# A change to a kernel

A Trainium2 kernel in raw Bass. Each change is traced through the code before it is run; then its result is given, and at the end why.

## The inputs

From the reference program:

~~~python
kernel_name = 'mk_flamingo_gated_d1_seqx_r4_635fb9'
~~~

The reference program's inputs, by name, type and shape:

~~~text
x: float32 [32, 128, 512]
ctx_512: float32 [32, 128, 128]
g_xattn: float32 [1]
g_ffn: float32 [1]
L0_xattn_Wq: float32 [2048, 512]
L0_xattn_w_kc_q: float32 [16, 128, 384]
L0_xattn_w_kc_kv: float32 [16, 128, 128]
L0_xattn_W_qr: float32 [16, 384, 64]
L0_xattn_W_kr: float32 [16, 128, 64]
L0_xattn_Wo: float32 [512, 2048]
L0_ffn_router: float32 [512, 8]
L0_ffn_w_up_gate: float32 [8, 512, 704]
L0_ffn_w_down: float32 [8, 352, 512]
L0_ffn_shared_w_up_gate: float32 [512, 2816]
L0_ffn_shared_w_down: float32 [1408, 512]
~~~

## The kernel

This version passes the check below. Parts that the changes do not touch are left out, as marked.

~~~python
from contextlib import ExitStack
import concourse.bass as bass
from concourse import mybir
F32 = mybir.dt.float32
BF16 = mybir.dt.bfloat16
I32 = mybir.dt.int32
F16 = mybir.dt.float16
ALU = mybir.AluOpType
ACT = mybir.ActivationFunctionType
AX = mybir.AxisListType
P = 128
NB = 32
S = 128
D = 512
KT = D // P
H = 16
R = 64
DQ = 384
NPAIR = H // 2
UPB = 4
NU = NB * UPB
# ... lines 22 to 25 left out
E = 8
I = 352
# ... lines 28 to 33 left out
IW = [P, P, I - 2 * P]
# ... lines 35 to 37 left out
NS = E * TPX
IP = IT * P
TOKEN_MID = NB * S // 2
HI, LO = 0, 1
PASSES = ((HI, HI), (HI, LO), (LO, HI))
FIRST_STEP, LOOP_STEP, LOOPS, LAST_STEP = -24, 16, 5, 135
FFN_FIRST = 98
BODY = 16
def build(nc, x, kv_t, kv_n, gates, Wq, w_qk, W_qr, W_kr, w_kv, Wo_t, router, tables, ident, w_shared, w_expert,
          route_const, token_ids, out):
    ctx = ExitStack()
    with ctx:
        def sem(name):
            return ctx.enter_context(nc.semaphore(name))
# ... lines 52 to 56 left out
        def words(n):
            at = taken[0]
            taken[0] += (n + 7) // 8 * 8
            assert taken[0] <= ARENA, taken[0]
            return arena[:, at:at + n]
        def halves(region):
            return region.bitcast(BF16)
        ident_sb = words(P)
# ... lines 65 to 67 left out
        tanh_sb = words(2)
# ... lines 69 to 82 left out
        M_w = halves(M_region).rearrange("p (l h n) -> p l h n", l=2, h=H)
        BM_region = arena[:, bm_at:taken[0]]
        k_region = words(2 * NPAIR * 512)
# ... lines 86 to 90 left out
        kT = [halves(k_region[:, g * 2048:(g + 1) * 2048]).rearrange("p (l m n) -> p l m n", l=2, m=NPAIR)
              for g in range(2)]
        xT1_region = words(2 * KT * 256)
        xT1 = [halves(xT1_region[:, g * 1024:(g + 1) * 1024]).rearrange("p (l t n) -> p l t n", l=2, t=KT)
               for g in range(2)]
        kvT_region = words(2 * 256)
        kvT = [halves(kvT_region[:, g * 256:(g + 1) * 256]).rearrange("p (l n) -> p l n", l=2) for g in range(2)]
        kvN_region = words(2 * 256)
        kvN = [halves(kvN_region[:, g * 256:(g + 1) * 256]).rearrange("p (l b n) -> p l b n", l=2, b=2)
               for g in range(2)]
        kvT_raw = words(512).rearrange("p (r n) -> p r n", r=2)
        kvN_raw = words(256).rearrange("p (b n) -> p b n", b=2)
        rope_a = words(256)
        rope_b = words(256)
# ... lines 105 to 120 stand in the diff
        xn2_rows = [halves(words(D)).rearrange("p (l n) -> p l n", l=2) for _ in range(2)]
        stats = words(4 * 6).rearrange("p (c n) -> p c n", c=4)
        mean = words(4)
# ... lines 124 to 126 left out
        rstd = words(4)
        newton = words(4)
        work_region = arena[:, work_at:taken[0]]
        stage = words(2 * H * (D // 2 + 32))
        wqk_sb = stage[:, 0:3 * H * P].rearrange("p (t h k) -> p t h k", t=3, h=H)
        wqr_sb = stage[:, 3 * H * P:3 * H * (P + R)].rearrange("p (t h r) -> p t h r", t=3, h=H)
# ... lines 133 to 139 stand in the diff
        assert factor_at + 4 * (D + P) <= taken[0]
        mf_w = halves(arena[:, factor_at:factor_at + 4 * (D + P)]).rearrange("p (s l n) -> p s l n", s=4, l=2)
        wsh_raw = wo_wkv[:, 0:3 * PIECE].rearrange("p (s n) -> p s n", s=3)
        wsh = [halves(stage[:, i * SLICE:(i + 1) * SLICE]).rearrange("p (l n) -> p l n", l=2) for i in range(6)]
        wsh += [halves(k_region[:, i * SLICE:(i + 1) * SLICE]).rearrange("p (l n) -> p l n", l=2) for i in range(5)]
        wx = [halves(BM_region[:, i * XW:(i + 1) * XW]).rearrange("p (l n) -> p l n", l=2) for i in range(2)]
# ... lines 146 to 149 left out
        def reuse(n, r=1):
            at = used[r]
            used[r] += n
            assert used[r] <= spare[r].shape[1], (used, spare[r].shape)
            return spare[r][:, at:at + n]
# ... lines 155 to 180 left out
        score_bank = [bank("score0"), bank("score1")]
        t_bank = bank("t_bank")
        c_bank = bank("c_bank")
        o_bank = [bank("o0"), bank("o1")]
        p_bank = bank("p_bank")
# ... lines 186 to 192 stand in the diff
        xd_bank = [o_bank[0], o_bank[1]]
        x1_d = nc.dram_tensor("x1_d", [NB, S, D], F32, kind="Internal").ap()
        xn2_d = nc.dram_tensor("xn2_d", [NB * S, 2 * D], BF16, kind="Internal").ap()
        y_d = nc.dram_tensor("y_d", [8, S, D], F32, kind="Internal").ap()
        xrow_d = nc.dram_tensor("xrow_d", [E * CAP, D], F32, kind="Internal").ap()
# ... lines 198 to 208 left out
        xln_in, kvt_in, kvn_in = sem("xln_in"), sem("kvt_in"), sem("kvn_in")
        xres_in = [sem("xres_in0"), sem("xres_in1")]
        x1_out = [sem("x1_out0"), sem("x1_out1")]
# ... lines 212 to 218 stand in the diff
        l2_mm, l2_up, xn2_lo = sem("l2_mm"), sem("l2_up"), sem("xn2_lo")
        xn1_hi, xn1_lo = sem("xn1_hi"), sem("xn1_lo")
        xT1_in = [sem("xT1_in0"), sem("xT1_in1")]
        lg_mm, lg_up, xn2_hi = sem("lg_mm"), sem("lg_up"), sem("xn2_hi")
        stat1, stat2 = sem("stat1"), sem("stat2")
        rsqrt_step, xn1_ready, xn2_ready = sem("rsqrt_step"), sem("xn1_ready"), sem("xn2_ready")
# ... lines 225 to 240 left out
        turn_begun, pad_zero = sem("turn_begun"), sem("pad_zero")
# ... lines 242 to 247 left out
        def wait(eng, s, c, per, it):
            if it is None:
                if c > 0:
                    eng.wait_ge(s, c)
            else:
                assert c > 0
                eng.wait_ge(s, it * per + c)
        def at(c, per, it):
            return c if it is None else it * per + c
# ... lines 257 to 264 left out
        def within(i, n):
            return 0 <= i < n
        def head_of(hg, h):
            return 8 * (hg // 2) + 2 * h + hg % 2
# ... lines 269 to 284 left out
        def attention_over(eng):
            for s, c in ((o_mm, NB), (x1_done, NB), (lg_mm, NB), (lg_up, NB), (xn2_ready, NB), (xn2_lo, NB),
                         (ropeN_step, 6 * NG)):
                eng.wait_ge(s, c)
            for p in range(2):
                for s in (x1_out, xn2_out):
                    eng.wait_ge(s[p], 16 * NB // 2)
        @block.sync
# ... lines 293 to 298 stand in the diff
                        wait(sp, ropeT_step, 5 * g, 10, it)
                        sp.dma_start(kvT_raw, kv_t[at(g, 2, it)]).then_inc(kvt_in, 16)
                if m == 5:
                    g = (k + 11) // 8
                    if within(g, NG):
                        wait(sp, ropeN_step, 6 * g, 12, it)
                        sp.dma_start(kvN_raw, kv_n[at(g, 2, it)]).then_inc(kvn_in, 16)
# ... lines 306 to 312 stand in the diff
                        for s in range(2):
                            wait(sp, xn1_lo, 2 * g + s + 1, 4, it)
                            if it is not None:
                                sp.sem_inc(turn_begun, 1)
                            sp.dma_start_transpose(
                                xT1[g % 2].rearrange("p l t n -> p (l t) n")[:, :, s * S:(s + 1) * S],
                                xn1_rows[s].rearrange("p l n -> p (l n)")).then_inc(xT1_in[g % 2], 16)
                if m == 4:
                    g = k // 8 + 3
                    if within(g, NG) and g > 0:
                        wait(sp, xn1_lo, 2 * g, 4, it)
# ... lines 324 to 334 stand in the diff
                        wait(sp, xn2_lo, b + 1, 4, it)
                        sp.dma_start(xn2_b[at(b, 4, it)],
                                     xn2_rows[b % 2].rearrange("p l n -> p (l n)")).then_inc(xn2_out[b % 2], 16)
# ... lines 338 to 345 stand in the diff
            def load_xs(g, it, parts=range(4)):
                for i in parts:
                    sp.dma_start_transpose(xs[g % 2].rearrange("p l t n -> p (l t) n")[:, :, i * S:(i + 1) * S],
                                           xn2_g[at(g, 2, it), i * S:(i + 1) * S]).then_inc(xs_in[g % 2], 16)
            wo_h = Wo_t.rearrange("(h k) n -> h k n", h=H)
            def load_m(h):
                wait(sp, mf_lo, h - 3, 0, None)
                sp.dma_start(mf_ring[:, h % 4, 0:D], wo_h[h]).then_inc(wo_in[h % 4], 16)
                sp.dma_start(mf_ring[:, h % 4, D:], w_kv[h]).then_inc(wo_in[h % 4], 16)
            def load_wsh(n):
                sp.wait_ge(m_mm, H)
                wait(sp, wsh_lo, n - 2, 0, None)
                sp.dma_start(wsh_raw[:, n % 3, :], w_shared[n // 2, :, (n % 2) * PIECE:(n % 2 + 1) * PIECE])\
                    .then_inc(wsh_in[n % 3], 16)
            def load_wx(n, it):
                wait(sp, wx_lo, n - 1, 8, it)
                sp.dma_start(wx_raw[:, n % 2, :], w_x[at(n // 4, 2, it), n % 4]).then_inc(wx_in[n % 2], 16)
# ... lines 363 to 373 left out
            sp.dma_start(ident_sb, ident).then_inc(table_in, 16)
# ... lines 375 to 394 left out
            sp.wait_ge(scored, NU // 2)
# ... lines 396 to 417 left out
            def expert_step(k, it):
# ... lines 419 to 433 left out
                if within(i, NS):
                    wait(sp, xhl, i + 1, 20, it)
                    if it is not None:
                        sp.sem_inc(turn_begun, 1)
# ... lines 438 to 456 left out
            def shared_step(v, it):
# ... lines 458 to 467 left out
                if v >= 34 and m == 5 and g < 8:
                    wait(sp, y_out, 16 * 4 * (g + 2), 128, it)
                    sp.dma_start(y_sb, x1_t[at(g, 2, it)]).then_inc(y_in, 16)
                if m == 0 and 3 <= g < 7:
                    wait(sp, gu_mm, 11 * g, 22, it)
                    if it is not None:
                        sp.sem_inc(turn_begun, 1)
                    load_xs(g + 1, it)
            def store_out(t, c, it):
                wait(sp, comb_2, c + 1, 8, it)
                sp.dma_start(out[at(t, 8, it)], y_sb[:, t % 4, :]).then_inc(y_out, 16)
# ... lines 479 to 484 left out
        def _(pe):
            def step(k, it):
                m = k % 8
                u = k
                if within(u, NU):
                    b, hg = u // 4, u % 4
                    wait(pe, ct_lo, u + 1, 16, it)
                    if hg == 0:
                        wait(pe, x1_done, b - 1, 4, it)
                        if u == 0:
                            pe.wait_ge(m_lo, H)
# ... lines 496 to 529 stand in the diff
                        for n, (a, w) in enumerate(PASSES):
                            for s in range(2):
                                rows = slice(s * R, (s + 1) * R)
                                mm = pe.matmul(score_bank[s][:, i * S:(i + 1) * S], lhsT=qT[g % 2][rows, a, mp, cols],
                                               rhs=kT[g % 2][rows, w, mp, cols], start=(n == 0), stop=(n == 2))
                    mm.then_inc(scored, 1)
# ... lines 536 to 542 stand in the diff
                        pe.wait_ge(kr_lo, 1)
                    if j == 0:
                        wait(pe, xT1_in[g % 2], 32 * (g // 2 + 1), 32, it)
                    if j == 1:
                        wait(pe, ropeT_step, 5 * (g + 1), 10, it)
                    for half in range(2):
# ... lines 549 to 551 left out
                        if j % 2 == 0:
                            for n in range(3 * KT):
                                t, (a, w) = n // 3, PASSES[n % 3]
                                mm = pe.matmul(o, lhsT=B_w[:, a, t, cols], rhs=xT1[g % 2][:, w, t, :],
                                               start=(n == 0), stop=(n == 3 * KT - 1))
                        else:
                            for n, (a, w) in enumerate(PASSES):
                                mm = pe.matmul(o, lhsT=Kr_w[:, a, cols], rhs=kvT[g % 2][:, w, :],
                                               start=(n == 0), stop=(n == 2))
                    mm.then_inc(pr_mm, 1)
# ... lines 562 to 565 left out
            def misc_free(b, bl, it):
                for s, c, top in ((l2_up, b, NB), (lg_up, bl, NB)):
                    wait(pe, s, min(c, top) if it is None else c, 4, it)
            def misc(k, it):
                m = k % 8
                c = k // 8
                if m in (4, 5):
                    b = 2 * (c - 1) + m - 4
                    if within(b, NB):
                        wait(pe, xn2_ready, b + 1, 4, it)
                        misc_free(b, 2 * (c - 1), it)
                        ln_transposes(xn2[:, b % 2, :], l2_mm)
                if m in (6, 7):
                    b = 2 * (c - 1) + m - 6
                    if within(b, NB):
                        wait(pe, l2_up, b + 1, 4, it)
                        misc_free(2 * c, b, it)
                        for t in range(KT):
                            mm = pe.matmul(m_bank[:, 0:E], lhsT=xT32[:, b % 2, t * P:(t + 1) * P],
                                           rhs=router_sb[:, t * E:(t + 1) * E], start=(t == 0), stop=(t == KT - 1))
                        mm.then_inc(lg_mm, 1)
            def ln_transposes(rows, done):
                for t in range(KT):
                    mm = pe.transpose(m_bank[:, t * P:(t + 1) * P], rows[:, t * P:(t + 1) * P], ident_sb)
                mm.then_inc(done, 1)
            def fuse_m(h):
# ... lines 592 to 596 left out
                for n, (a, w) in enumerate(PASSES):
                    mm = pe.matmul(o_bank[h % 2][:, :], lhsT=mf_w[:, h % 4, a, D:], rhs=mf_w[:, h % 4, w, 0:D],
                                   start=(n == 0), stop=(n == 2))
                mm.then_inc(m_mm, 1)
            for half in range(2):
                for h in range(8):
                    if h % 4 == 0:
                        pe.wait_ge(wa_in[2 * half + h // 4], 32)
                    for t in range(3):
                        mm = pe.matmul(ab_bank[half][:, h * R:(h + 1) * R], lhsT=wqk_sb[:, t, 8 * half + h, :],
# ... lines 607 to 611 left out
            for n in range(8):
# ... lines 613 to 620 left out
                for h in range(8):
                    for i, (a, w) in enumerate(PASSES):
                        mm = pe.matmul(ab_bank[(n + 2) % 4][:, h * R:(h + 1) * R],
# ... lines 624 to 627 left out
            def gate_up(v, it):
# ... lines 629 to 634 left out
                for c in range(2):
                    dst = (gate_bank, up_bank)[c][v % 2]
                    for n in range(3 * KT):
                        t, (a, w) = n // 3, PASSES[n % 3]
                        col = t * 2 * P + c * P
                        mm = pe.matmul(dst[:, :], lhsT=wsh[m][:, a, col:col + P], rhs=xs[g % 2][:, w, t, :],
                                       start=(n == 0), stop=(n == 3 * KT - 1))
                mm.then_inc(gu_mm, 1)
            def down(v, it):
# ... lines 644 to 647 left out
                for t in range(4):
                    for n, (a, w) in enumerate(PASSES):
                        mm = pe.matmul(acc_bank[t][:, :], lhsT=hsh[v % 2][:, a, t * P:(t + 1) * P],
# ... lines 651 to 667 left out
            for v in range(22):
# ... lines 669 to 676 left out
                if v == 14:
                    pe.wait_ge(h_mul, 13)
                    pe.wait_ge(onehots, 8)
                    for n in range(2 * NB):
                        mm = pe.matmul(gate_bank[0][:, 0:NS], lhsT=low_is[:, n // NB, n % NB, :],
                                       rhs=high_is[:, n // NB, n % NB, :], start=(n == 0), stop=(n == 2 * NB - 1))
                    mm.then_inc(slots_mm, 1)
# ... lines 684 to 697 left out
            def expert_gate_up(i, it):
# ... lines 699 to 703 left out
                for c, (banks, done) in enumerate(((gate_bank, xgate_mm), (up_bank, xup_mm))):
                    for n in range(3 * KT):
                        t, (a, w) = n // 3, PASSES[n % 3]
                        col = t * 2 * I + c * I
                        mm = pe.matmul(banks[i % 2][:, 0:I], lhsT=xgT[i % 4][:, a, t, :],
                                       rhs=wx[e % 2][:, w, col:col + I], start=(n == 0), stop=(n == 3 * KT - 1))
                    mm.then_inc(done, 1)
            def expert_down(i, it):
# ... lines 712 to 714 left out
                for j in range(IT):
                    for n, (a, w) in enumerate(PASSES):
                        col = KT * 2 * I + j * D
                        mm = pe.matmul(xd_bank[i % 2][:, :], lhsT=hxT[i % 4][0:IW[j], a, j, :],
                                       rhs=wx[e % 2][0:IW[j], w, col:col + D], start=(j == 0 and n == 0),
                                       stop=(j == IT - 1 and n == 2))
                mm.then_inc(xd_mm, 1)
# ... lines 722 to 732 left out
            for v in range(23, 89):
                shared_step(v)
        @block.scalar
# ... lines 736 to 760 stand in the diff
                        act.copy(M_w[:, HI, h, :], o_bank[h % 2][:, :]).then_inc(m_hi, 1)
                    for h in (2 * (k + 12) + 4, 2 * (k + 12) + 5):
                        if h < H:
                            upper_mf(h)
                c = k // 8
                if m == 2 and within(c + 2, NG):
                    g = c + 2
                    wait(act, xT1_in[(g - 1) % 2], 32 * ((g - 1) // 2 + 1), 32, it)
                    for s in range(2):
                        wait(act, xn1_ready, 2 * g + s + 1, 4, it)
                        act.copy(xn1_rows[s][:, HI, :], x_ln[:, s, :]).then_inc(xn1_hi, 1)
                if m in (4, 5):
                    b = 2 * (c - 1) + m - 4
                    if within(b, NB):
                        wait(act, xn2_ready, b + 1, 4, it)
                        wait(act, xn2_out[b % 2], 16 * (b // 2), 32, it)
                        act.copy(xn2_rows[b % 2][:, HI, :], xn2[:, b % 2, :]).then_inc(xn2_hi, 1)
                        wait(act, l2_mm, b + 1, 4, it)
                        act.copy(xT32[:, b % 2, :], m_bank[:, :]).then_inc(l2_up, 1)
                if m in (6, 7):
                    b = 2 * (c - 1) + m - 6
                    if within(b, NB):
                        wait(act, lg_mm, b + 1, 4, it)
# ... lines 784 to 791 stand in the diff
                act.copy(mf_w[:, h % 4, HI, :], mf_ring[:, h % 4, :]).then_inc(mf_hi, 1)
            def upper_piece(q, it):
                if within(q, 8 * NG):
                    wait(act, pr_mm, q + 1, 16, it)
                    g, j = q // 8, q % 8
                    jp = slice(2 * (j // 2), 2 * (j // 2) + 2)
                    dst = (qT, kT)[j % 2][g % 2]
                    if q == 9:
                        act.wait_ge(b_mm, 4)
                    act.copy(dst[:, HI, jp, :],
                             piece_bank(q)[:, :].rearrange("p (m n) -> p m n", m=2)).then_inc(pr_hi, 1)
            def split_wsh(n):
                act.wait_ge(wsh_in[n % 3], 16 * (n // 3 + 1))
                act.copy(wsh[n // 2][:, HI, (n % 2) * PIECE:(n % 2 + 1) * PIECE], wsh_raw[:, n % 3, :])\
                    .then_inc(wsh_hi, 1)
            def split_wx(n, it):
# ... lines 808 to 811 left out
                act.copy(wx[e % 2][:, HI, r * XPIECE:(r + 1) * XPIECE], wx_raw[:, n % 2, :]).then_inc(wx_hi, 1)
# ... lines 813 to 816 left out
            def upper_wq(h):
                if h % 4 == 0:
                    act.wait_ge(wq_in[h // 4], 16)
                act.copy(Wq_w[h // 8][:, HI, h % 8, :], Wq_sb[:, h, :]).then_inc(wq_hi, 1)
# ... lines 821 to 837 left out
            act.copy(Kr_w[:, HI, :], kr_stage).then_inc(kr_hi, 1)
            act.wait_ge(const_in, 64)
            act.activation(tanh_sb, gate_sb, ACT.Tanh).then_inc(tanh_done, 1)
# ... lines 841 to 851 left out
            for v in range(1, 22):
                if v == 4:
                    act.wait_ge(ranked, 1)
                    act.copy(rt_rank, gate_bank[0][:, 0:N8])
                    act.copy(rt_count, gate_bank[0][:, N8:2 * N8]).then_inc(rank_up, 1)
# ... lines 857 to 861 left out
                if v == 3:
                    act.wait_ge(gap_done, 1)
                    act.activation(rt_exp, rt_gap, ACT.Exp).then_inc(exp_done, 1)
# ... lines 865 to 868 left out
            def expert_step(k, it):
# ... lines 870 to 876 left out
                if within(i, NS):
                    wait(act, xd_mm, i + 1, 20, it)
                    wait(act, xo_out[i % 4], 16 * (i // 4), 80, it)
                    act.copy(xo[:, i % 4, :], xd_bank[i % 2][:, :]).then_inc(xo_up, 1)
# ... lines 881 to 889 left out
        def _(dve):
            def lower(dst, src, hi):
                return dve.tensor_tensor(dst, src, hi, ALU.subtract)
            def step(k, it):
                m = k % 8
                c = k // 8
                g2, g1 = c - 1, c + 2
                def links(*which):
# ... lines 898 to 904 stand in the diff
                links(*((1, 2) if m == 0 else (10, 11)))
                if k % 4 == 3 and within(k // 4, NB):
                    b = k // 4
                    wait(dve, o_mm, b + 1, 4, it)
# ... lines 909 to 932 stand in the diff
                    wait(dve, pr_hi, q + 1, 16, it)
                    g, j = q // 8, q % 8
                    jp = slice(2 * (j // 2), 2 * (j // 2) + 2)
                    dst = (qT, kT)[j % 2][g % 2]
                    lower(dst[:, LO, jp, :], piece_bank(q)[:, :].rearrange("p (m n) -> p m n", m=2),
                          dst[:, HI, jp, :]).then_inc(pr_lo, 1)
                if m == 2 and within(c + 2, NG):
                    for s in range(2):
                        wait(dve, xn1_hi, 2 * (c + 2) + s + 1, 4, it)
                        lower(xn1_rows[s][:, LO, :], x_ln[:, s, :], xn1_rows[s][:, HI, :]).then_inc(xn1_lo, 1)
# ... lines 943 to 945 left out
                if -12 <= k < -4:
                    for h in (2 * (k + 12), 2 * (k + 12) + 1):
                        dve.wait_ge(m_hi, h + 1)
                        lower(M_w[:, LO, h, :], o_bank[h % 2][:, :], M_w[:, HI, h, :]).then_inc(m_lo, 1)
# ... lines 950 to 961 stand in the diff
                v, y, n = var_eps[:, cols], rstd[:, cols], newton[:, cols]
                m_e, m_o, q_e, q_o = (stats[:, cols, f] for f in (1, 4, 2, 5))
                mu, dif = mean[:, cols], mean_dif[:, cols]
                if i == 1:
                    if has2:
                        wait(dve, stat2, 2 * g2 + 2, 4, it)
                    if has1:
                        wait(dve, stat1, 2 * g1 + 2, 4, it)
                    dve.tensor_tensor(mu, m_e, m_o, ALU.add)
                    dve.tensor_tensor(dif, m_e, m_o, ALU.subtract)
                    dve.tensor_tensor(v, q_e, q_o, ALU.add).then_inc(rsqrt_step, 1)
                    return
                wait(dve, rsqrt_step, RSQRT_OPS * g1 + i - 1, 2 * RSQRT_OPS, it)
                if i == 2:
                    dve.tensor_scalar(mu, mu, 0.5, None, ALU.mult)
# ... lines 977 to 990 left out
                elif i % 4 == 0:
                    ins = dve.tensor_scalar(n, n, -0.5, 1.5, ALU.mult, ALU.add)
                else:
                    ins = dve.tensor_tensor(y, y, n, ALU.mult)
                ins.then_inc(rsqrt_step, 1)
            def norms(g2, g1, it):
                if within(g2, NG) or within(g1, NG):
                    wait(dve, rsqrt_step, RSQRT_OPS * (g1 + 1), 2 * RSQRT_OPS, it)
                if within(g1, NG):
                    for s in range(2):
                        dve.tensor_scalar(x_ln[:, s, :], x_ln[:, s, :], mean[:, 2 + s:3 + s],
                                          rstd[:, 2 + s:3 + s], ALU.subtract, ALU.mult).then_inc(xn1_ready, 1)
                if within(g2, NG):
                    for s in range(2):
# ... lines 1005 to 1011 stand in the diff
                lower(A_w[:, LO, 8 * half:8 * half + 8, :].rearrange("p h r -> p (h r)"), ab_bank[half][:, :],
                      A_w[:, HI, 8 * half:8 * half + 8, :].rearrange("p h r -> p (h r)")).then_inc(a_lo, 1)
            def lower_wq(h):
                dve.wait_ge(wq_hi, h + 1)
                lower(Wq_w[h // 8][:, LO, h % 8, :], Wq_sb[:, h, :], Wq_w[h // 8][:, HI, h % 8, :])\
                    .then_inc(wq_lo[0], 1)
            def lower_b(n):
                dve.wait_ge(b_hi, n + 1)
                cols = slice((n // KT) * 512, (n // KT + 1) * 512)
                lower(B_w[:, LO, n % KT, cols], ab_bank[(n + 2) % 4][:, :], B_w[:, HI, n % KT, cols]).then_inc(b_lo, 1)
# ... lines 1022 to 1033 left out
            lower(Kr_w[:, LO, :], kr_stage, Kr_w[:, HI, :]).then_inc(kr_lo, 1)
# ... lines 1035 to 1037 left out
            def hidden(v, it):
                wait(dve, silu_done, v + 1, 22, it)
                dve.tensor_tensor(h32[v % 2], silu[v % 2], up_bank[v % 2][:, :], ALU.mult).then_inc(h_mul, 1)
                wait(dve, h_mul, v + 1, 22, it)
                dve.tensor_copy(hsh[v % 2][:, HI, :], h32[v % 2]).then_inc(h_hi, 1)
                wait(dve, h_hi, v + 1, 22, it)
                lower(hsh[v % 2][:, LO, :], h32[v % 2], hsh[v % 2][:, HI, :]).then_inc(h_lo, 1)
            def add_shared(g, it):
                if g < 7:
                    wait(dve, acc_mm, g + 1, 2, it)
                wait(dve, y_in, 16 * (g + 1 if it is None and g < 2 else g + 3), 32, it)
                for t in range(4):
# ... lines 1050 to 1052 left out
                    dve.scalar_tensor_tensor(out=y_sb[:, t, :], in0=acc_bank[t][:, :], scalar=tanh_sb[:, 1:2],
                                             in1=y_sb[:, t, :], op0=ALU.mult, op1=ALU.add).then_inc(y_done, 1)
            def add_experts(t, it):
# ... lines 1056 to 1061 left out
                for c, done in enumerate((comb_1, comb_2)):
                    dve.scalar_tensor_tensor(out=y_sb[:, i, :], in0=r_sb[:, 2 * i + c, :],
                                             scalar=weight_now[:, 2 * i + c:2 * i + c + 1], in1=y_sb[:, i, :],
                                             op0=ALU.mult, op1=ALU.add).then_inc(done, 1)
# ... lines 1066 to 1140 left out
            def lower_wsh(n):
                dve.wait_ge(wsh_hi, n + 1)
                cols = slice((n % 2) * PIECE, (n % 2 + 1) * PIECE)
                lower(wsh[n // 2][:, LO, cols], wsh_raw[:, n % 3, :], wsh[n // 2][:, HI, cols]).then_inc(wsh_lo, 1)
# ... lines 1145 to 1148 left out
            for v in range(2, 22):
# ... lines 1150 to 1165 left out
                if v == 13:
                    dve.wait_ge(slots_mm, 1)
                    dve.tensor_scalar(slot_tokens, gate_bank[0][:, 0:NS], float(TOKEN_MID), None,
                                      ALU.add).then_inc(slots_up, 1)
            add_shared(1, None)
            def expert_step(k, it):
                if within(k, NS):
                    wait(dve, xsilu, k + 1, 20, it)
                    wait(dve, xup_mm, k + 1, 20, it)
                    dve.tensor_tensor(h32[k % 2][:, 0:I], silu[k % 2][:, 0:I], up_bank[k % 2][:, 0:I],
                                      ALU.mult).then_inc(xmul, 1)
                    wait(dve, xmul, k + 1, 20, it)
                    wait(dve, hxT_in[(k - 2) % 4], 16 * ((k - 2) // 4 + 1), 80, it)
                    dve.tensor_copy(h_rows[k % 2][:, HI, 0:I], h32[k % 2][:, 0:I]).then_inc(xhh, 1)
                    wait(dve, xhh, k + 1, 20, it)
                    lower(h_rows[k % 2][:, LO, 0:I], h32[k % 2][:, 0:I], h_rows[k % 2][:, HI, 0:I]).then_inc(xhl, 1)
# ... lines 1182 to 1199 left out
        def _(pool):
# ... lines 1201 to 1203 left out
            def step(k, it):
                m = k % 8
                c = k // 8
# ... lines 1207 to 1213 stand in the diff
                                       rden[:, u % 4, :].unsqueeze(2).broadcast_to([P, 4, S]),
                                       ALU.mult).then_inc(normed, 1)
                if m in (4, 5):
                    b = 2 * (c - 1) + m - 4
                    if within(b, NB):
                        wait(pool, xn2_hi, b + 1, 4, it)
                        pool.tensor_tensor(xn2_rows[b % 2][:, LO, :], xn2[:, b % 2, :], xn2_rows[b % 2][:, HI, :],
                                           ALU.subtract).then_inc(xn2_lo, 1)
# ... lines 1222 to 1237 left out
                if m == 4 and within((k + 4) // 8, NG):
# ... lines 1239 to 1247 left out
                    link(pool.tensor_tensor(a, kvN_raw, both(2), ALU.mult), 1)
                    link(pool.tensor_tensor(b[:, :, 0:hf], kvN_raw[:, :, hf:P],
                                            tab[:, 3, 0:hf].unsqueeze(1).broadcast_to([P, 2, hf]), ALU.mult), 2)
                    link(pool.tensor_tensor(b[:, :, hf:P], kvN_raw[:, :, 0:hf],
                                            tab[:, 3, hf:P].unsqueeze(1).broadcast_to([P, 2, hf]), ALU.mult), 3)
# ... lines 1253 to 1260 stand in the diff
                                   ALU.subtract).then_inc(mf_lo, 1)
            def lower_wsh(n):
                pool.wait_ge(wsh_hi, n + 1)
                cols = slice((n % 2) * PIECE, (n % 2 + 1) * PIECE)
                pool.tensor_tensor(wsh[n // 2][:, LO, cols], wsh_raw[:, n % 3, :], wsh[n // 2][:, HI, cols],
                                   ALU.subtract).then_inc(wsh_lo, 1)
# ... lines 1267 to 1271 left out
            for h in range(1, H, 2):
                pool.wait_ge(wq_hi, h + 1)
                pool.tensor_tensor(Wq_w[h // 8][:, LO, h % 8, :], Wq_sb[:, h, :], Wq_w[h // 8][:, HI, h % 8, :],
                                   ALU.subtract).then_inc(wq_lo[1], 1)
# ... lines 1276 to 1279 left out
            def wait_first(s, c, per, it, i):
                wait(pool, s, c, per, it)
                if it is not None:
                    pool.tensor_tensor(waited[:, i:i + 1], one, one, ALU.add)
            attention_over(pool)
            def lower_wx(n, it):
                e, cols = n // 4, slice((n % 4) * XPIECE, (n % 4 + 1) * XPIECE)
                wait(pool, wx_hi, n + 1, 8, it)
                pool.tensor_tensor(wx[e % 2][:, LO, cols], wx_raw[:, n % 2, :], wx[e % 2][:, HI, cols],
                                   ALU.subtract).then_inc(wx_lo, 1)
# ... lines 1290 to 1384 left out
~~~

## The check

Each version is built for the chip and then run in the instruction-level simulator with its race detector on. The run must end, and the outputs must be finite and agree with the reference within bounds. A version can fail by a data race, a semaphore race, a deadlock, NaN or inf, wrong values, a read of memory that it has not written, or a refusal by the build. The simulator fills memory that was never written with NaN and refuses most reads of bytes that still belong to an earlier tile. The race detector takes semaphore waits and drains, with what follows from them, as order. Queue order serves between TensorE's matmuls and transposes, except in the row-tile case below; on another engine it does not order a compute instruction's write after an earlier compute instruction's read, whatever the distance. It also counts as data races, when nothing orders them, two engines on one PSUM bank and 32-partition quadrant, reads included; two matmuls from different row tiles of one tiling mode into one bank and quadrant; and two Pool instructions in which different Q7 cores both read or both write the same 16 partitions, the cores being counted from each operand's start partition. A wait on an engine's compute instruction covers its earlier compute instructions. Most reads of SBUF or PSUM bytes last written under another tensor's name are refused, padding included.

## Change 1, to the kernel above

~~~diff
--- before.py
+++ after.py
@@ -105,16 +105,17 @@
         prob_region = words(4 * 512)
         prob = prob_region.rearrange("p (u h n) -> p u h n", u=4, h=4)
         kr_at = taken[0]
-        pT_region = words(512)
-        pT = halves(pT_region).rearrange("p (l n) -> p l n", l=2)
-        cT_region = words(512)
-        cT = halves(cT_region).rearrange("p (l h n) -> p l h n", l=2, h=4)
+        cT_region = [words(512) for _ in range(2)]
+        cT = [halves(r).rearrange("p (l h n) -> p l h n", l=2, h=4) for r in cT_region]
+        share = [halves(k_region[:, 4096 + i * 512:4608 + i * 512]).rearrange("p (l n) -> p l n", l=2) for i in range(2)]
+        pT = [halves(k_region[:, 5120 + i * 512:5632 + i * 512]).rearrange("p (l n) -> p l n", l=2) for i in range(4)]
         neg_max = words(16).rearrange("p (u h) -> p u h", u=4)
         den = words(16).rearrange("p (u h) -> p u h", u=4)
         rden = words(16).rearrange("p (u h) -> p u h", u=4)
         x_ln = words(2 * D).rearrange("p (b n) -> p b n", b=2)
         xn1_rows = [halves(words(D)).rearrange("p (l n) -> p l n", l=2) for _ in range(2)]
-        x1 = words(2 * D).rearrange("p (b n) -> p b n", b=2)
+        x1_region = words(2 * D)
+        x1 = [r[:, i * D:(i + 1) * D] for r in (x1_region, k_region[:, 7168:8192]) for i in range(2)]
         factor_at = taken[0]
         xn2 = words(2 * D).rearrange("p (b n) -> p b n", b=2)
         xT32 = words(2 * D).rearrange("p (b n) -> p b n", b=2)
@@ -133,7 +134,7 @@
         Wq_sb = M_region.rearrange("p (h d) -> p h d", h=H)
         A_w = halves(prob_region[:, 0:H * R]).rearrange("p (l h r) -> p l h r", l=2, h=H)
         Wq_w = [halves(r).rearrange("p (l h d) -> p l h d", l=2, h=H // 2) for r in (k_region[:, 4096:], stage[:, 0:4096])]
-        assert pT_region.shape == cT_region.shape
+        assert cT_region[0].shape == cT_region[1].shape
         kr_stage = arena[:, kr_at:kr_at + H * R]
         wo_wkv = words(4 * (D + P))
         mf_ring = wo_wkv.rearrange("p (s n) -> p s n", s=4)
@@ -186,7 +187,8 @@
         m_bank = bank("m_bank")
         ab_bank = [score_bank[0], score_bank[1], o_bank[0], o_bank[1]]
         def piece_bank(q):
-            return score_bank[1] if q % 2 == 1 and q < 8 else p_bank
+            return score_bank[1] if q % 2 == 1 and q < 6 else p_bank
+        ctx_bank = [c_bank, t_bank]
         acc_bank = [o_bank[0], o_bank[1], t_bank, c_bank]
         gate_bank = [score_bank[0], p_bank]
         up_bank = [score_bank[1], m_bank]
@@ -212,7 +214,7 @@
         xn2_out = [sem("xn2_out0"), sem("xn2_out1")]
         scored, maxed, exped, inverted, normed = (sem("scored"), sem("maxed"), sem("exped"), sem("inverted"),
                                                   sem("normed"))
-        pt_mm, pt_hi, pt_lo = sem("pt_mm"), sem("pt_hi"), sem("pt_lo")
+        share_hi, share_lo, pT_in = sem("share_hi"), sem("share_lo"), [sem(f"pT_in{i}") for i in range(4)]
         ct_mm, ct_hi, ct_lo = sem("ct_mm"), sem("ct_hi"), sem("ct_lo")
         o_mm, x1_done = sem("o_mm"), sem("x1_done")
         pr_mm, pr_hi, pr_lo = sem("pr_mm"), sem("pr_hi"), sem("pr_lo")
@@ -293,6 +295,13 @@
         def _(sp):
             def step(k, it):
                 m = k % 8
+                u = k + 3
+                if within(u, NU):
+                    wait(sp, share_lo, u + 1, 16, it)
+                    if it is not None:
+                        sp.sem_inc(turn_begun, 1)
+                    sp.dma_start_transpose(pT[u % 4].rearrange("p l (h n) -> p (l h) n", h=4),
+                                           share[u % 2].rearrange("p l n -> p (l n)")).then_inc(pT_in[u % 4], 16)
                 if m == 1:
                     g = (k + 23) // 8
                     if within(g, NG):
@@ -306,7 +315,7 @@
                 if k % 4 == 0 and within(k // 4 - 1, NB):
                     b = k // 4 - 1
                     wait(sp, x1_done, b + 1, 4, it)
-                    sp.dma_start(x1_d[at(b, 4, it)], x1[:, b % 2, :]).then_inc(x1_out[b % 2], 16)
+                    sp.dma_start(x1_d[at(b, 4, it)], x1[b % 4]).then_inc(x1_out[b % 2], 16)
                 if m == 3:
                     g = k // 8 + 2
                     if within(g, NG):
@@ -324,11 +333,11 @@
                         sp.dma_start(x_ln, x_g[at(g, 2, it)]).then_inc(xln_in, 16)
                 if m == 2:
                     g = k // 8 - 1
-                    for b in (2 * g + 2, 2 * g + 3):
+                    for b in (2 * g + 4, 2 * g + 5):
                         if within(b, NB):
-                            wait(sp, x1_out[b % 2], 16 * (b // 2), 32, it)
-                            wait(sp, xn2_ready, b - 1, 4, it)
-                            sp.dma_start(x1[:, b % 2, :], x[at(b, 4, it)]).then_inc(xres_in[b % 2], 16)
+                            wait(sp, x1_out[b % 2], 16 * (b // 2 - 1), 32, it)
+                            wait(sp, xn2_ready, b - 3, 4, it)
+                            sp.dma_start(x1[b % 4], x[at(b, 4, it)]).then_inc(xres_in[b % 2], 16)
                 if m in (6, 7):
                     b = 2 * (k // 8 - 1) + m - 6
                     if within(b, NB):
@@ -338,8 +347,8 @@
                 if -12 <= k < -8:
                     load_m(2 * (k + 12) + 8)
                     load_m(2 * (k + 12) + 9)
-                if it is None and within(k - FFN_FIRST + 1, 12):
-                    load_wsh(k - FFN_FIRST + 1)
+                if it is None and (k - FFN_FIRST) % 2 == 1 and within((k - FFN_FIRST + 1) // 2, 12):
+                    load_wsh((k - FFN_FIRST + 1) // 2)
             x_g = x.rearrange("(g b) s d -> g s b d", b=2)
             xn2_b = xn2_d.rearrange("(b s) n -> b s n", b=NB)
             xn2_g = xn2_d.rearrange("(g r) n -> g r n", g=8)
@@ -496,34 +505,27 @@
                     n = 0
                     for h in range(4):
                         for a, w in PASSES:
-                            mm = pe.matmul(o_bank[b % 2][:, :], lhsT=cT[:, a, h, :], rhs=M_w[:, w, head_of(hg, h), :],
+                            mm = pe.matmul(o_bank[b % 2][:, :], lhsT=cT[u % 2][:, a, h, :], rhs=M_w[:, w, head_of(hg, h), :],
                                            start=(hg == 0 and n == 0), stop=(hg == 3 and n == 11))
                             n += 1
                     if hg == 3:
                         mm.then_inc(o_mm, 1)
-                u = k + 1
+                u = k + 2
                 if within(u, NU):
                     g, b = u // 8, u // 4
-                    wait(pe, pt_lo, u + 1, 16, it)
-                    wait(pe, ct_lo, u, 16, it)
+                    wait(pe, pT_in[u % 4], 16 * (u // 4 + 1), 64, it)
+                    wait(pe, ct_lo, u - 1, 16, it)
                     if u % 8 == 0:
                         wait(pe, ropeN_step, 6 * (g + 1), 12, it)
                     for n, (a, w) in enumerate(PASSES):
-                        mm = pe.matmul(c_bank[:, :], lhsT=kvN[g % 2][:, a, b % 2, :], rhs=pT[:, w, :],
+                        mm = pe.matmul(ctx_bank[u % 2][:, :], lhsT=kvN[g % 2][:, a, b % 2, :], rhs=pT[u % 4][:, w, :],
                                        start=(n == 0), stop=(n == 2))
                     mm.then_inc(ct_mm, 1)
-                u = k + 2
-                if within(u, NU):
-                    wait(pe, normed, u + 1, 16, it)
-                    wait(pe, pt_lo, u, 16, it)
-                    for h in range(4):
-                        mm = pe.transpose(t_bank[:, h * S:(h + 1) * S], prob[:, u % 4, h, :], ident_sb)
-                    mm.then_inc(pt_mm, 1)
-                u = k + 4
+                u = k + 6
                 if within(u, NU) and u % 2 == 0:
                     g, b, hg = u // 8, u // 4, u % 4
                     wait(pe, exped, u, 16, it)
-                    wait(pe, pr_lo, 8 if u == 0 else 8 * g + 2 * hg + 4, 16, it)
+                    wait(pe, pr_lo, 6 if u == 0 else 8 * g + 2 * hg + 4, 16, it)
                     cols = slice((b % 2) * S, (b % 2 + 1) * S)
                     for i in range(4):
                         mp = 2 * hg + i
@@ -536,7 +538,7 @@
                 q = k + 12
                 if within(q, 8 * NG):
                     g, j = q // 8, q % 8
-                    wait(pe, pr_lo, q if q >= 8 else q - 1, 16, it)
+                    wait(pe, pr_lo, q if q >= 6 else q - 1, 16, it)
                     if q in (0, 1):
                         pe.wait_ge(b_lo, 4 + 4 * q)
                     if q == 1:
@@ -736,25 +738,21 @@
         def _(act):
             def step(k, it):
                 m = k % 8
-                u = k + 1
+                u = k + 4
+                if within(u, NU):
+                    wait(act, normed, u + 1, 16, it)
+                    wait(act, pT_in[(u - 2) % 4], 16 * ((u - 2) // 4 + 1), 64, it)
+                    act.copy(share[u % 2][:, HI, :], prob[:, u % 4].rearrange("p h n -> p (h n)"))\
+                        .then_inc(share_hi, 1)
+                if k % 2 == 1:
+                    exps(k + 6, it)
+                u = k + 2
                 if within(u, NU):
                     wait(act, ct_mm, u + 1, 16, it)
-                    act.copy(cT[:, HI].rearrange("p h n -> p (h n)"), c_bank[:, :]).then_inc(ct_hi, 1)
-                u = k + 2
-                if within(u, NU):
-                    wait(act, pt_mm, u + 1, 16, it)
-                    act.copy(pT[:, HI, :], t_bank[:, :]).then_inc(pt_hi, 1)
-                if k % 2 == 1:
-                    upper_piece(k + 12, it)
-                u = k + 4
-                if within(u, NU):
-                    wait(act, maxed, u + 1, 16, it)
-                    for h in range(4):
-                        mm = act.activation(prob[:, u % 4, h, :], score_bank[u % 2][:, h * S:(h + 1) * S], ACT.Exp,
-                                            bias=neg_max[:, u % 4, h:h + 1], accum_out=den[:, u % 4, h:h + 1])
-                    mm.then_inc(exped, 1)
+                    act.copy(cT[u % 2][:, HI].rearrange("p h n -> p (h n)"), ctx_bank[u % 2][:, :]).then_inc(ct_hi, 1)
                 if k % 2 == 0:
-                    upper_piece(k + 12, it)
+                    exps(k + 6, it)
+                upper_piece(k + 12, it)
                 if -12 <= k < -4:
                     for h in (2 * (k + 12), 2 * (k + 12) + 1):
                         act.wait_ge(m_mm, h + 1)
@@ -784,8 +782,15 @@
                         act.copy(logits[:, b, :] if it is None else logits[:, bass.ds(at(b, 4, it), 1), :],
                                  m_bank[:, 0:E] if it is None else
                                  m_bank[:, 0:E].rearrange("p (o e) -> p o e", o=1)).then_inc(lg_up, 1)
-                if it is None and within(k - FFN_FIRST, 12):
-                    split_wsh(k - FFN_FIRST)
+                if it is None and (k - FFN_FIRST) % 2 == 0 and within((k - FFN_FIRST) // 2, 12):
+                    split_wsh((k - FFN_FIRST) // 2)
+            def exps(u, it):
+                if within(u, NU):
+                    wait(act, maxed, u + 1, 16, it)
+                    for h in range(4):
+                        mm = act.activation(prob[:, u % 4, h, :], score_bank[u % 2][:, h * S:(h + 1) * S], ACT.Exp,
+                                            bias=neg_max[:, u % 4, h:h + 1], accum_out=den[:, u % 4, h:h + 1])
+                    mm.then_inc(exped, 1)
             def upper_mf(h):
                 act.wait_ge(wo_in[h % 4], 32 * (h // 4 + 1))
                 wait(act, m_mm, h - 3, 0, None)
@@ -898,7 +903,7 @@
                     if m in (0, 1) and (within(g2, NG) or within(g1, NG)):
                         for i in which:
                             rsqrt_link(i, g2, g1, it)
-                u = k + 3
+                u = k + 5
                 if within(u, NU):
                     wait(dve, exped, u + 1, 16, it)
                     dve.reciprocal(rden[:, u % 4, :], den[:, u % 4, :]).then_inc(inverted, 1)
@@ -909,24 +914,19 @@
                     wait(dve, xres_in[b % 2], 16 * (b // 2 + 1), 32, it)
                     if b == 0:
                         dve.wait_ge(tanh_done, 1)
-                    dve.scalar_tensor_tensor(out=x1[:, b % 2, :], in0=o_bank[b % 2][:, :], scalar=tanh_sb[:, 0:1],
-                                             in1=x1[:, b % 2, :], op0=ALU.mult, op1=ALU.add).then_inc(x1_done, 1)
-                u = k + 1
+                    dve.scalar_tensor_tensor(out=x1[b % 4], in0=o_bank[b % 2][:, :], scalar=tanh_sb[:, 0:1],
+                                             in1=x1[b % 4], op0=ALU.mult, op1=ALU.add).then_inc(x1_done, 1)
+                if k % 2 == 1:
+                    row_max(k + 6, it)
+                u = k + 2
                 if within(u, NU):
                     wait(dve, ct_hi, u + 1, 16, it)
-                    lower(cT[:, LO].rearrange("p h n -> p (h n)"), c_bank[:, :],
-                          cT[:, HI].rearrange("p h n -> p (h n)")).then_inc(ct_lo, 1)
+                    lower(cT[u % 2][:, LO].rearrange("p h n -> p (h n)"), ctx_bank[u % 2][:, :],
+                          cT[u % 2][:, HI].rearrange("p h n -> p (h n)")).then_inc(ct_lo, 1)
                 links(*((3, 4) if m == 0 else (12, 13)))
-                u = k + 2
-                if within(u, NU):
-                    wait(dve, pt_hi, u + 1, 16, it)
-                    lower(pT[:, LO, :], t_bank[:, :], pT[:, HI, :]).then_inc(pt_lo, 1)
+                if k % 2 == 0:
+                    row_max(k + 6, it)
                 links(*((5,) if m == 0 else (14,)))
-                u = k + 4
-                if within(u, NU):
-                    wait(dve, scored, u // 2 + 1, 8, it)
-                    dve.tensor_reduce(neg_max[:, u % 4, :], score_bank[u % 2][:, :].rearrange("p (h n) -> p h n", h=4),
-                                      AX.X, ALU.max, negate=True).then_inc(maxed, 1)
                 links(*((6, 7) if m == 0 else (15, 16)))
                 q = k + 12
                 if within(q, 8 * NG):
@@ -950,12 +950,17 @@
                 if k % 4 == 3 and within(k // 4, NB):
                     b = k // 4
                     wait(dve, x1_done, b + 1, 4, it)
-                    dve.bn_stats(stats[:, b % 2, :], x1[:, b % 2, :]).then_inc(stat2, 1)
+                    dve.bn_stats(stats[:, b % 2, :], x1[b % 4]).then_inc(stat2, 1)
                 if m == 6 and within(c + 3, NG):
                     g = c + 3
                     wait(dve, xln_in, 16 * (g + 1), 32, it)
                     for s in range(2):
                         dve.bn_stats(stats[:, 2 + s, :], x_ln[:, s, :]).then_inc(stat1, 1)
+            def row_max(u, it):
+                if within(u, NU):
+                    wait(dve, scored, u // 2 + 1, 8, it)
+                    dve.tensor_reduce(neg_max[:, u % 4, :], score_bank[u % 2][:, :].rearrange("p (h n) -> p h n", h=4),
+                                      AX.X, ALU.max, negate=True).then_inc(maxed, 1)
             def rsqrt_link(i, g2, g1, it):
                 has2, has1 = within(g2, NG), within(g1, NG)
                 cols = slice(0 if has2 else 2, 4 if has1 else 2)
@@ -1005,7 +1010,7 @@
                         b = 2 * g2 + s
                         wait(dve, xn2_lo, b - 1, 4, it)
                         wait(dve, l2_mm, b - 1, 4, it)
-                        dve.tensor_scalar(xn2[:, s, :], x1[:, s, :], mean[:, s:s + 1], rstd[:, s:s + 1],
+                        dve.tensor_scalar(xn2[:, s, :], x1[b % 4], mean[:, s:s + 1], rstd[:, s:s + 1],
                                           ALU.subtract, ALU.mult).then_inc(xn2_ready, 1)
             def lower_a(half):
                 dve.wait_ge(a_hi, half + 1)
@@ -1207,7 +1212,12 @@
                 if -12 <= k < -6:
                     lower_mf(2 * (k + 12) + 4)
                     lower_mf(2 * (k + 12) + 5)
-                u = k + 3
+                u = k + 4
+                if within(u, NU):
+                    wait(pool, share_hi, u + 1, 16, it)
+                    pool.tensor_tensor(share[u % 2][:, LO, :], prob[:, u % 4].rearrange("p h n -> p (h n)"),
+                                       share[u % 2][:, HI, :], ALU.subtract).then_inc(share_lo, 1)
+                u = k + 5
                 if within(u, NU):
                     wait(pool, inverted, u + 1, 16, it)
                     pool.tensor_tensor(prob[:, u % 4], prob[:, u % 4],
@@ -1253,8 +1263,8 @@
                     link(pool.tensor_tensor(kvN[g % 2][:, HI], a, b, ALU.add), 4)
                     link(pool.tensor_tensor(a, a, b, ALU.add), 5)
                     link(pool.tensor_tensor(kvN[g % 2][:, LO], a, kvN[g % 2][:, HI], ALU.subtract), 6)
-                if it is None and within(k - FFN_FIRST, 12):
-                    lower_wsh(k - FFN_FIRST)
+                if it is None and (k - FFN_FIRST) % 2 == 0 and within((k - FFN_FIRST) // 2, 12):
+                    lower_wsh((k - FFN_FIRST) // 2)
             def lower_mf(h):
                 pool.wait_ge(mf_hi, h + 1)
                 pool.tensor_tensor(mf_w[:, h % 4, LO, :], mf_ring[:, h % 4, :], mf_w[:, h % 4, HI, :],
~~~

### Trace

1. Inventory, in the diff's order.
- Memory: the `pT`/`cT` words become two `cT` slots. `share` (2) lies at k_region 4096-5119, `pT` (4) at 5120-7167, and `x1[2]`, `x1[3]` at 7168-8191.
- Banks: `piece_bank` switches at q = 6, and `ctx_bank` is c_bank/t_bank by u parity.
- Semaphores: `share_hi`, `share_lo` and four `pT_in` replace `pt_*`. `xres_in` and `x1_out` stay two each.
- SP: transpose of unit k+3; x1 stores and loads on `x1[b % 4]`, loads one group earlier; `load_wsh` every second step.
- PE: context u=k+2, PE transposes removed, scores u=k+6.
- ACT: share k+4, exps k+6, cT k+2. DVE: reciprocal k+5, row_max k+6, ct lower k+2. Pool: share_lo k+4, normalization k+5.

2. Space and aliases. 512+512 words were removed and 512+512 added, so later offsets and `kr_stage` (1024 words) do not move. `k_region` has 2*8*512 = 8192 words; kT ends at 4096 and the new pieces end at exactly 8192. `Wq_w[0]` also lies at 4096 on. Could share[0] overwrite it before PE reads it? The first share needs normed 1, hence scored 1, and PE reached that after `pe.wait_ge(b_lo, 4 + 4 * q)` with q = 1, meaning b_lo 8. All eight B products are finished by then. The x load into x1[2] at SP k=2 stands behind share_lo 6, which follows from the same chain.

3. Transpose operands. `share` is 1024 bf16 per partition, and the destination view is [128, 8, 128]. Block (l,h) becomes prob transposed, which is what `pT[:, w, :]` needs. The dtype is two-byte, the destination is SBUF, and the issuer is SP like the xT1 transposes, so there is one transposing stream. Only the loop copies add `turn_begun` increments; its consumers, if any, are left out.

4. share and pT rings. ACT share u waits for `pT_in[(u - 2) % 4]`: u=0 and 1 give count 0, u=2 gives pT_in[0] at 16, u=20 gives pT_in[2] at 80. Thus share[u%2] has been read. Does DMA u overwrite pT[u%4] while PE reads unit u-4? Before share u at ACT step u-4, ACT step u-5 waited for ct_mm of unit u-3. This covers u-4. Two transposes on one pT_in are separated too: share u+2 waited for unit u's DMA. Per turn a slot gets 4*16 = 64, matching the period.

5. prob and statistics. Exps u overwrites prob[u-4]. ACT at step u-6 has just waited, in share u-2, for pT_in of unit u-4, whose DMA stood behind share_lo of u-4, so Pool's read is finished. neg_max, written for u at DVE step u-6, follows the wait for exped of u-1. rden for u follows exped u, and ACT had waited normed u-2 before that. All are covered.

6. PSUM. Context u waits `ct_lo, u - 1`, so unit u-2 has left ctx_bank[u%2]. cT[u%2] is rewritten after ct_mm u, behind the output product of u-2 on PE. Piece q=5 is the last in score_bank[1]; scores u=0 wait pr_lo 6. Piece q=6 waits 6 and q=7 waits 7, both in p_bank. Scores u=2 wait 8, lowered at DVE k=-5 for PE k=-4.

7. Progress, at step k=2. PE context 4 needs SP step 1, which needs Pool share 4 at step 0, which needs normed 4 from Pool step -1 and exps 4 from ACT step -2. Row_max 8 needs scores 8, issued at PE step 2 after exped 8, from ACT step 1. At odd k, DVE's o_mm wait precedes row_max, but PE's output product comes first in its step and uses ct_lo from step k-2. No cycle is seen.

8. x1 bytes. At k=8c+2, SP loads b=2c+2 and 2c+3. For b=4, k=10: `x1_out[b % 2], 16 * (b // 2 - 1)` is 16, met by b=0's store (issued k=4); xn2_ready 1 covers b=0's last read. Byte reuse is ordered. For x1_out, b=2's store comes at k=12, behind that wait at k=10, so those increments do not mix.

9. Do the x1 loads mix on xres_in? Before the change, loading b+2 waited for x1_out of b, hence x1_done of b, hence DVE's wait on xres_in for b. Now:
- k=-6: SP issues b=0, `then_inc(xres_in[0], 16)`.
- k=2: SP issues b=2 on the same xres_in[0]. The counts are `16 * (1 - 1)` = 0 and xn2_ready -1, so no wait is emitted.
- k=3: DVE waits `xres_in[0]` at 16 for b=0.
SP's own waits up to k=2 (share_lo 6, xn1_lo and the like) come from attention and LN1 and never pass through xres_in. No other printed reader of xres_in exists before DVE k=3. Both loads may therefore be in flight when DVE waits for 16.

10. Does SP's queue save it? The Trainium skill's DMA page says completion is not FIFO per issuing engine and asks for one semaphore per in-flight slot: a later DMA's increments can fill an earlier wait. Part of b=2 and part of b=0 can make 16, and DVE would then add onto x1[0] before its rows have landed.

11. Middle trip: k=18 loads b=6 after waiting x1_out[0] 32 (b=0 and b=2 stored). DVE waits xres_in[0] at 48 for b=4 at k=19. Loads 4 and 6 are both outstanding and nothing orders load 4's completion before load 6. The odd sem is the same: b=3 issued at k=2, b=1 awaited at k=7. The last pair is b=30 at k=114 against b=28 at k=115.

12. wsh loads: n=0 at SP k=97, split and lowered at k=98; n=11 at 119 and 120. Slots 0-5 lie in stage, not k_region. The later loads' waits are partly left out.

13. Weighing. Slots grew to four while xres_in stayed at two, and the wait that kept one load outstanding per semaphore moved two batches back. The ambiguity exists on every schedule, from the first b=0 wait. The consequent early read of x1 would be a data race but stems from the same wait. The forecast is a semaphore race on xres_in; the remaining doubt is whether the detector treats loads from one queue as ordered.

Verdict before the run: it fails with a semaphore race (chance of passing: 17 in 100).

### Result

The version passed the check. It also gave the right result on a Trainium2 chip.

## Why change 1 passed

A near version failed with a data race:

~~~text
PsumBankConflict: PSUM bank conflict (core 0): Activation READ(p_bank) and the earlier PE WRITE(p_bank) both use PSUM bank 6, partitions 0-31, and nothing orders them: the earlier instruction is PE instruction #426 and engine Activation is only synchronized with PE instructions through #414.
Prior Instruction I-2046 :  PE Matmult out=[dt.float32@p_bank_set+256:[[512, 128], [1, 256]]] in=[dt.bfloat16@arena_set+58912:[[106400, 128], [1, 256]], dt.bfloat16@arena_set+46496:[[106400, 128], [1, 128]]] start_tensor_calc=False stop_tensor_calc=True tile_size=(128, 128) tile_position=(0, 0)  update:S[pr_mm]++1
[cut]
~~~

From that version to this one:

~~~diff
--- before.py
+++ after.py
@@ -539,5 +539,5 @@
                 if within(q, 8 * NG):
                     g, j = q // 8, q % 8
-                    wait(pe, pr_lo, q if q >= 8 else q - 1, 16, it)
+                    wait(pe, pr_lo, q if q >= 6 else q - 1, 16, it)
                     if q in (0, 1):
                         pe.wait_ge(b_lo, 4 + 4 * q)
~~~

The easiest place to break is p_bank at the moved bank switch. `piece_bank` now sends q = 6 and q = 7 both to p_bank, because scores u = 0 takes score_bank[1] after pr_lo 6. Back-to-back pieces in one bank need the earlier one lowered first. `wait(pe, pr_lo, q if q >= 6 else q - 1, 16, it)` makes q = 7 wait for pr_lo 7, so ACT and DVE have finished with piece 6. At q = 6 the near version's wait of 5 would have sufficed, since q = 5 used score_bank[1].

The near version kept `q >= 8`, so q = 7 waited only for 6. Its message has ACT reading p_bank while PE #426 writes it, with ACT synchronized only through #414. The write is likely the second half of piece 7 (`+256`, 256 columns) and the read piece 6. The rule comes from the check and the PSUM page: two engines on one bank and quadrant need order, reads included.

The `xres_in` loads hold too: by SP k = 2, share_lo 6 implies pT_in[3] at 16, from a transpose issued after the load of b = 0.

The trace in hindsight. Steps 9 and 10 went wrong. Step 9 says "Both loads may therefore be in flight"; it looked only for waits on `xres_in` and did not follow the waits on later DMAs from SP. Load 0 is issued at k = -6 and the unit-3 transpose at k = 0. Share 5 waits for `pT_in[(u - 2) % 4]`, and SP waits for share_lo 6 before load 2. The DMA page says a semaphore increment lands after every earlier write from that SDMA engine. If both DMAs use all 16 engines, as 128 partitions suggest, load 0 has landed. Step 10 quoted only the page's general warning.

Step 11 fails alike: at k = 18, share_lo 22 implies unit 19's transpose, issued at k = 16, after load 4 at k = 10. At k = 114, share_lo 118 implies unit 115's, issued at k = 112. Step 13's ambiguity "on every schedule" therefore falls. Whether the detector uses this chain or queue order is not shown. Step 6 had the p_bank waits right.

To carry over. When a change makes consecutive pieces share a PSUM bank, recount the writer's wait from the first piece in that bank. Before calling two DMAs on one semaphore concurrent, follow the waits on later DMAs over the same engines.
